# A change to a kernel

A Trainium2 kernel in raw Bass. Each change is traced through the code before it is run; then its result is given, and at the end why.

## The inputs

The reference program's inputs, by name, type and shape:

~~~text
x: float32 [4, 512, 128]
ctx_1024: float32 [4, 77, 128]
L0_ffn_gate_w: float32 [128, 8]
L0_ffn_bias: float32 [8]
L0_ffn_up_w: float32 [8, 128, 512]
L0_ffn_up_b: float32 [8, 512]
L0_ffn_down_w: float32 [8, 512, 128]
L0_ffn_down_b: float32 [8, 128]
L0_ffn_sw_up: float32 [128, 512]
L0_ffn_sb_up: float32 [512]
L0_ffn_sw_down: float32 [512, 128]
L0_ffn_sb_down: float32 [128]
~~~

## The kernel

This version passes the check below. Parts that the changes do not touch are left out, as marked.

~~~python
from contextlib import ExitStack
import concourse.bass as bass
from concourse import mybir
F32 = mybir.dt.float32
F16 = mybir.dt.float16
BF16 = mybir.dt.bfloat16
U32 = mybir.dt.uint32
ALU = mybir.AluOpType
ACT = mybir.ActivationFunctionType
AX_X = mybir.AxisListType.X
P = 128
B, S, H = 4, 512, 128
SMALL = 77
TILES = B * S // P
TPB = S // P
BLOCKS = 16
W = S // BLOCKS
STEPS = SMALL + BLOCKS - 1
# ... lines 19 to 22 left out
PER = 3
QS = -(-(SMALL + 1) // PER)
ABOVE = PER * QS - SMALL
GROUP = 32
# ... lines 27 to 37 left out
E, TOP = 8, 2
I = 4 * H
NCH = I // P
SLOTS = 2
Y_SLOTS = 4
HALVES = 2
ET = 2 * P
PARTS = ET // P
TILES_EACH = B * S // ET
CAPACITY = B * S + ET
PAD_ROW = E * CAPACITY
POOL_PATH = B - 1
# ... lines 50 to 55 stand in the diff
    with ExitStack() as stack:
        def sb(name, shape, dt=F32):
            return stack.enter_context(nc.sbuf_tensor(name, shape, dt))
        def sem(name):
            return stack.enter_context(nc.semaphore(name))
        banks = [stack.enter_context(nc.psum_tensor(f"bank{i}", [P, 512], F32)) for i in range(8)]
        arena_a = sb("arena_a", [P, STEPS * (W + 1)])
        arena_b = sb("arena_b", [P, max((STEPS + 1) * (W + 1), (B - 1) * NCH * S // 2)])
        arena_c = sb("arena_c", [P, STEPS * (W + 1)])
# ... lines 65 to 68 left out
        best = arena_c[0:LANES, :].rearrange("l (s w) -> l s w", w=W + 1)
# ... lines 70 to 79 left out
        x_sb = sb("x_sb", [P, TILES, H])
        ctx_sb = sb("ctx_sb", [SMALL, B, H])
        ident = sb("ident", [P, P])
        ones = sb("ones", [P, SMALL])
# ... lines 84 to 87 left out
        stats = sb("stats", [P, TILES, 6])
        mv = sb("mv", [P, TILES, 2])
        sd = sb("sd", [P, TILES])
        rstd = sb("rstd", [P, TILES])
        shift = sb("shift", [P, TILES])
        row_and_place = sb("row_and_place", [P, TILES, H + 2])
        y = row_and_place[:, :, 0:H]
        row_hi = row_and_place[:, :, 0:H // 2].bitcast(F16)
        row_lo = row_and_place[:, :, H // 2:H].bitcast(F16)
# ... lines 97 to 100 left out
        ctxsq = sb("ctxsq", [SMALL, H])
# ... lines 102 to 105 left out
        x2 = sb("x2", [P, TILES, H])
        padding = sb("padding", [P, PARTS, H + 2])
        def piece(n):
            return arena_d[:, n * I:(n + 1) * I] if n < D_PIECES else arena_g[:, (n - D_PIECES) * I:(n - D_PIECES + 1) * I]
        exits = arena_b[:, 0:PER * S].bitcast(F16).rearrange("p (k s) -> p k s", k=PER)
        def halves(arena, first, n=1):
            return arena[:, first * S // 2:(first + n) * S // 2].bitcast(F16)
        targets = [halves(arena_b, 2 * PER + k) for k in range(PER)]
        stays = [halves(arena_c, k) for k in range(PER)]
        lowered = [halves(arena_c, PER + k) for k in range(PER)]
        below = halves(arena_c, 2 * PER)
# ... lines 117 to 126 left out
        ctx_terms = sb("ctx_terms", [SMALL, TERMS, B, H], BF16)
        minus_small = sb("minus_small", [SMALL, SMALL], BF16)
        up_hi = sb("up_hi", [P, (E + 1) * I], F16)
        up_lo = sb("up_lo", [P, (E + 1) * I], F16)
        down_hi = sb("down_hi", [P, (E + 1) * I], F16)
        down_lo = sb("down_lo", [P, (E + 1) * I], F16)
# ... lines 133 to 137 left out
        up_bias = sb("up_bias", [P, E + 1, NCH])
        tile_bias = sb("tile_bias", [P, EXPERT_TILES, NCH])
        shared_b = sb("shared_b", [P, 1])
        gatesT = sb("gatesT", [P, TILES * E])
        same_token = sb("same_token", [P, TILES, E])
        logits = sb("logits", [P, TILES, E])
        score = sb("score", [P, TILES, E])
        score2 = sb("score2", [P, TILES, E])
        top = sb("top", [P, TOP, TILES])
        is_top = sb("is_top", [P, TILES, E])
        met = sb("met", [P, TILES, E])
        pick = sb("pick", [P, TOP, TILES, E])
        picked = sb("picked", [P, TILES, E], F16)
        denom = sb("denom", [P, TILES])
        part = sb("part", [P, TOP, TILES, E])
        gates = sb("gates", [P, TILES, E])
        not_earlier = sb("not_earlier", [P, P], F16)
        ones16 = sb("ones16", [P, P], F16)
        carry_on = [sb(f"carry_on{i}", [P, E, t1 - t0]) for i, (t0, t1) in enumerate(ROUTED)]
        first_row = sb("first_row", [P, len(ROUTED) + 1, E])
        thresholds = sb("thresholds", [P, E, TILES_EACH])
        tile_no = sb("tile_no", [P, EXPERT_TILES])
# ... lines 160 to 184 stand in the diff
                n *= m
            n = n // 2 if dt == F16 else n
            view = arena[:, start:start + n]
            view = view.bitcast(F16) if dt == F16 else view
            names = " ".join("abc"[:len(shape)])
            sizes = dict(zip("abc", shape))
            return view.rearrange(f"p ({names}) -> p {names}", **sizes), start + n
        x_flat = x_sb[:].rearrange("p n d -> p (n d)")
        result, at = within(x_flat, 0, (B, TPB, H))
        hid, at = within(arena_f, 0, (SLOTS, HALVES, I * PARTS // HALVES))
        hid_hi, at = within(arena_d, TILES * H, (SLOTS, HALVES, I * PARTS // HALVES), F16)
        shared_hi = [within(arena_b, b * NCH * S // 2, (NCH, S), F16)[0] for b in range(B - 1)]
        shared_hi.append(within(arena_f, 2 * B * S, (NCH, S), F16)[0])
        y_row, at = within(arena_d, at, (Y_SLOTS, PARTS, H))
        S_LAST = at
        xT, at = within(arena_a, TILES * P, (SLOTS, HALVES * ET), F16)
        x_row, at = within(arena_f, B * S, (ROW_HOMES, PARTS * (H + 2)))
        x_row = x_row.rearrange("p k (n d) -> p k n d", n=PARTS)
        hid_lo, at = within(arena_g, 0, (SLOTS, HALVES, I * PARTS // HALVES), F16)
# ... lines 204 to 209 left out
        row_and_place2, at = within(arena_c, 0, (TILES, H + 2))
        weight = row_and_place[:, :, H + 1], row_and_place2[:, :, H + 1]
        peak = sb("peak", [P, B, TPB])
        peak_eps = sb("peak_eps", [P, B, TPB])
        inv_peak = sb("inv_peak", [P, B, TPB])
        dist_dram = nc.dram_tensor("dist_dram", (DRAM_ROWS, PITCH), F32, kind="Internal")
        choice_dram = nc.dram_tensor("choice_dram", (DRAM_ROWS, CHOICE_PITCH), F16, kind="Internal")
        sorted_dram = nc.dram_tensor("sorted_dram", (PAD_ROW + ET, H + 2), F32, kind="Internal")
        expert_dram = nc.dram_tensor("expert_dram", (TOP * B * S, H), F32, kind="Internal")
# ... lines 219 to 226 left out
        pool_step = sem("pool_step")
# ... lines 228 to 293 left out
        route = sem("route")
# ... lines 295 to 297 left out
        gates_ready = sem("gates_ready")
        gatesT_in_psum = sem("gatesT_in_psum")
        gatesT_ready = sem("gatesT_ready")
        bias_cleared = sem("bias_cleared")
        bias_in = sem("bias_in")
        slots_ready = sem("slots_ready")
# ... lines 304 to 310 stand in the diff
        second_places = sem("second_places")
        second_in = [sem(f"second_in{b}") for b in range(B)]
        pool_held = sem("pool_held")
        path_by_pool = sem("path_by_pool")
        x_row_in = [sem(f"x_row_in{k}") for k in range(ROW_HOMES)]
        xT_in_psum = sem("xT_in_psum")
# ... lines 317 to 352 left out
        def batch_tiles(b):
            return slice(b * TPB, (b + 1) * TPB)
        def group_list(g):
            return list(range(g * TPB, (g + 1) * TPB))
        def skewed(dram, s0, s1):
            return bass.AP(tensor=dram, offset=(PAD + s0 - (BLOCKS - 1)) * PITCH + B * S - W,
                           ap=[[PITCH - W, LANES], [PITCH, s1 - s0], [1, W]])
        def matrix_rows(dram, r0, r1, b0=0, b1=B, c0=0, c1=S):
            return bass.AP(tensor=dram, offset=(PAD + r0 + BLOCKS * b0) * PITCH + (B - 1 - b0) * S + c0,
# ... lines 362 to 364 left out
        def skewed_choice(s0, s1):
            return bass.AP(tensor=choice_dram, offset=(PAD + s0 - (BLOCKS - 1)) * CHOICE_PITCH + CHOICE_PITCH - 2 * W,
                           ap=[[CHOICE_PITCH - 2 * W, LANES], [CHOICE_PITCH, s1 - s0], [1, 2 * W]])
        def choice_rows(b, q0, q1):
            return bass.AP(tensor=choice_dram,
                           offset=(PAD + PER * q0 - ABOVE + BLOCKS * b) * CHOICE_PITCH + (B - 1 - b) * 2 * S,
                           ap=[[PER * CHOICE_PITCH, q1 - q0], [CHOICE_PITCH, PER], [1, 2 * S]])
        above_first = bass.AP(tensor=choice_dram, offset=(PAD - ABOVE) * CHOICE_PITCH + (B - 1) * 2 * S,
# ... lines 373 to 378 left out
        def read_results(engine, k):
            for b in range(B):
                first = k * B * S + b * S
# ... lines 382 to 388 left out
        def summed(n):
            return banks[n // TPB][:, n % TPB * H:(n % TPB + 1) * H]
        def walk(engine, b, meet):
            at, kept, word = [slice(0, 1)], 0, slice(0, 1)
            for n in range(1, QS):
                q = QS - n
                bits = engine.value_load(exits[b * GROUP + q:b * GROUP + q + 1, 0, word].bitcast(mybir.dt.uint16))
                column = bits & (2 * S - 2)
                word = bass.ds(column, 1)
                at.append(bass.ds(column, 1))
# ... lines 399 to 409 left out
        def _(sp):
# ... lines 411 to 413 left out
            for r0 in (-PAD, SMALL):
                sp.dma_start(matrix_rows(dist_dram, r0, r0 + PAD), big[:].unsqueeze(1).to_broadcast([PAD, B, S])
# ... lines 416 to 421 left out
            for k, (s0, s1) in enumerate(zip(DIST_BOUNDS, DIST_BOUNDS[1:])):
# ... lines 423 to 429 left out
            for e in range(E + 1):
                sp.dma_start(piece(2 * e), up_w[e] if e < E else sw_up).then_inc(stage_ld[e], 16)
                sp.dma_start(piece(2 * e + 1).rearrange("p (c d) -> p c d", d=H),
# ... lines 433 to 446 left out
            sp.wait_ge(choice_out[1], 16)
            read_rows(sp, 1, range(B))
            ship(2)
            ship(3)
            for k in (2, 3):
# ... lines 452 to 458 stand in the diff
                rows = sorted_dram.ap()[first, :].rearrange("(p n) d -> p n d", n=PARTS)
                sp.dma_start(rows, padding[:]).then_inc(pads_out, 16)
            sp.wait_ge(ffn_const_ready, 1)
            pad(slice(PAD_ROW, PAD_ROW + ET))
            for b in range(B):
                if b:
                    sp.wait_ge(row_lo_ready, b)
                else:
                    sp.wait_ge(row_lo_by_pool, 1)
                sp.dma_start(row_and_place2[:, batch_tiles(b), 0:H], row_and_place[:, batch_tiles(b), 0:H]
                             ).then_inc(second_in[b], 16)
            sp.wait_ge(ends_ready, 1)
# ... lines 471 to 479 stand in the diff
                load(j, j % ROW_HOMES)
                if j == ROW_HOMES:
                    sp.wait_ge(bias_cleared, 1)
                if j >= ROW_HOMES and j < ROW_HOMES + TILES:
                    t = j - ROW_HOMES
                    sp.dma_start(bias_of_tile[t * E:(t + 1) * E, t * H:(t + 1) * H], down_b).then_inc(bias_in, 16)
            for k in range(Y_SLOTS):
                sp.wait_ge(y_row_out[k], 16 * PARTS * len(range(k, EXPERT_TILES, Y_SLOTS)))
# ... lines 488 to 493 left out
        def _(pool):
            pool.memset(ident[:], 0.0).then_inc(pool_step, 1)
            pool.memset(ones[:], 1.0)
            pool.memset(eps[:], EPS)
            pool.wait_ge(pool_step, 1)
            pool.affine_select(out=ident[:], in_=ident[:], compare_op=ALU.not_equal, fill=1.0, base=0,
                               pattern=[[-1, P]], channel_multiplier=1).then_inc(const_ready, 1)
# ... lines 501 to 503 left out
            pool.memset(ends[:], 0.0).then_inc(pool_step, 1)
            pool.wait_ge(pool_step, 2)
            pool.affine_select(out=ends[:], in_=ends[:], compare_op=ALU.not_equal, fill=1.0, base=1 - BLOCKS,
                               pattern=[[-BLOCKS, B]], channel_multiplier=1).then_inc(pads_ready, 1)
# ... lines 508 to 510 left out
            pool.memset(of_batch[:, B - 1:B], -1.0).then_inc(pool_step, 1)
            pool.iota(columns[:], pattern=[[2, S]], base=1 - LOW, channel_multiplier=0,
                      allow_small_or_imprecise_dtypes=True)
            pool.wait_ge(pool_step, 3)
            pool.affine_select(out=own_q[:], in_=own_q[:], compare_op=ALU.not_equal, fill=1.0, base=0,
                               pattern=[[-GROUP, B], [-1, QS]], channel_multiplier=1)
            pool.affine_select(out=own_row[:], in_=own_row[:], compare_op=ALU.not_equal, fill=1.0, base=2,
                               pattern=[[-PER * GROUP, B], [-1, SMALL + 6]], channel_multiplier=PER)
            pool.affine_select(out=of_batch[:], in_=of_batch[:], compare_op=ALU.is_ge, fill=0.0, base=0,
                               pattern=[[-GROUP, B]], channel_multiplier=1).then_inc(pool_step, 1)
            pool.wait_ge(pool_step, 4)
            pool.affine_select(out=of_batch[:], in_=of_batch[:], compare_op=ALU.is_ge, fill=0.0, base=GROUP - 1,
                               pattern=[[GROUP, B]], channel_multiplier=-1)
            pool.tensor_tensor(own_q[:, 0:2], own_q[:, 0:2], own_q[:, 2:4], ALU.add)
            pool.tensor_tensor(own_row[:, 0:2], own_row[:, 0:2], own_row[:, 2:4], ALU.add).then_inc(pool_step, 1)
            pool.wait_ge(pool_step, 5)
            pool.tensor_tensor(own_q[:, 0], own_q[:, 0], own_q[:, 1], ALU.add)
            pool.tensor_tensor(own_row[:, 0], own_row[:, 0], own_row[:, 1], ALU.add).then_inc(walk_const_ready, 1)
# ... lines 529 to 533 left out
            pool.memset(ones16[:], 1.0)
            for kept in carry_on:
                pool.memset(kept[:], 1.0)
            pool.iota(thresholds[:], pattern=[[CAPACITY, E], [ET, TILES_EACH]], base=0, channel_multiplier=0,
                      allow_small_or_imprecise_dtypes=True)
            pool.iota(first_row[:, 0], pattern=[[CAPACITY, E]], base=0, channel_multiplier=0,
# ... lines 540 to 547 stand in the diff
            pool.memset(same_token[:, :, 0], 0.0)
            pool.iota(padding[:, :, H].bitcast(U32), pattern=[[0, PARTS]], base=TOP * B * S, channel_multiplier=0)
            pool.affine_select(out=ident16[:], in_=ident16[:], compare_op=ALU.not_equal, fill=1.0, base=0,
                               pattern=[[-1, P]], channel_multiplier=1)
            pool.affine_select(out=not_earlier[:], in_=not_earlier[:], compare_op=ALU.is_ge, fill=-1.0, base=-1,
                               pattern=[[1, P]], channel_multiplier=-1).then_inc(ffn_const_ready, 1)
            pool.affine_select(out=scale_up[:], in_=scale_up[:], compare_op=ALU.not_equal, fill=WSCALE, base=0,
                               pattern=[[-1, P]], channel_multiplier=1)
            pool.affine_select(out=minus_one[:], in_=minus_one[:], compare_op=ALU.not_equal, fill=-1.0, base=0,
                               pattern=[[-1, P]], channel_multiplier=1).then_inc(split_const_ready, 1)
            pool.wait_ge(small_hi, 1)
            pool.tensor_tensor(gate_lo[:], gate_ld[:], gate_hi[:], ALU.subtract).then_inc(weights_ready, 1)
# ... lines 560 to 562 left out
            def meet(q, column):
                group = slice(GROUP, 2 * GROUP)
                return pool.tensor_copy(met_at[group, q, :].unsqueeze(2), exits[group, :, column])
# ... lines 566 to 572 left out
            pool.tensor_tensor(held[:, POOL_PATH], held[:, POOL_PATH], columns[0:SMALL], ALU.subtract).then_inc(pool_held, 1)
            pool.wait_ge(pool_held, 2)
            pool.tensor_scalar(on_path[:, POOL_PATH], held[:, POOL_PATH], 0.0, None, ALU.is_equal).then_inc(path_by_pool, 1)
            pool.iota(row_and_place2[:, :, H].bitcast(U32), pattern=[[P, TILES]], base=B * S, channel_multiplier=1
                      ).then_inc(second_places, 1)
            pool.wait_ge(row_hi_ready, 1)
            pool.tensor_tensor(row_lo[:, batch_tiles(0)], y2[:, batch_tiles(0), :], row_hi[:, batch_tiles(0)], ALU.subtract
# ... lines 580 to 597 stand in the diff
                    place_of = x_row[:, j % ROW_HOMES, n, H:H + 1].bitcast(U32)
                    pool.indirect_dma_start(
                        out=expert_dram.ap(), in_=y_row[:, j % Y_SLOTS, n, :], in_offset=None,
                        out_offset=bass.IndirectOffsetOnAxis(ap=place_of, axis=0),
                        bounds_check=TOP * B * S - 1, oob_is_err=False
                    ).then_inc(y_row_out[j % Y_SLOTS], 16)
        @block.scalar
        def _(act):
# ... lines 606 to 629 left out
            act.activation(up_bias[:].rearrange("p e c -> p (e c)"), banks[0][:, 0:(E + 1) * NCH], ACT.Copy
# ... lines 631 to 633 left out
            for n in range(2 * (E + 1) + 1):
                if n < 2 * (E + 1):
                    hi = up_hi if n % 2 == 0 else down_hi
                    act.wait_ge(stage_ld[n // 2], 32)
                    act.activation(hi[:, n // 2 * I:(n // 2 + 1) * I], piece(n), ACT.Copy, scale=WSCALE
                                   ).then_inc(halves_hi, 1)
                if n:
                    lo = up_lo if n % 2 == 1 else down_lo
                    act.wait_ge(rest_in_psum, n)
                    act.activation(lo[:, (n - 1) // 2 * I:((n - 1) // 2 + 1) * I], banks[SPLIT_BANKS[(n - 1) % 2]][:],
# ... lines 644 to 653 left out
            def keep(to, row, a, scale, done):
                act.activation(to.rearrange("p (k c) -> p k c", c=W), row_choice[:, row, :, a, :], ACT.Copy, scale=scale
                               ).then_inc(done, 1)
# ... lines 657 to 661 left out
            def meet(q, column):
                group = slice(0, GROUP)
                return act.activation(met_at[group, q, :].unsqueeze(2), exits[group, :, column], ACT.Copy)
# ... lines 665 to 682 left out
            def high_rows(g):
                act.wait_ge(y2_ready, TPB * (g + 1))
# ... lines 685 to 709 left out
            def shared():
# ... lines 711 to 714 left out
                for n in range(B * NCH):
# ... lines 716 to 719 left out
                    act.activation(shared_g[:, n % 2, :], banks[S_UP_BANKS[n % 2]][:], ACT.Gelu,
                                   bias=up_bias[:, E, n % NCH:n % NCH + 1], scale=1.0 / WSCALE).then_inc(s_gelu_done, 1)
# ... lines 722 to 724 left out
                    if n == NCH - 1:
                        act.wait_ge(gatesT_in_psum, 1)
                        act.activation(gatesT[:], banks[GATES_BANK][:, 0:TILES * E], ACT.Copy).then_inc(gatesT_ready, 1)
# ... lines 728 to 761 left out
            for k in range(Y_SLOTS):
                act.wait_ge(y_row_out[k], 16 * PARTS * len(range(k, EXPERT_TILES, Y_SLOTS)))
# ... lines 764 to 770 left out
        def _(pe):
# ... lines 772 to 776 left out
            for b in range(B + 1):
                if b < B:
                    for n in range(TPB):
                        pe.wait_ge(y_ready, b * TPB + n + 1)
# ... lines 781 to 825 left out
            for end in range(2):
                o = banks[BOUNDS_BANK][0:SMALL, end * B:(end + 1) * B]
                for k in range(PER):
                    first = 2 + end + ABOVE - k
# ... lines 830 to 847 left out
            def ask_gate(g):
                pe.wait_ge(y2T_lo_ready, g + 1)
                for n, t in enumerate(group_list(g)):
                    cols = slice(t * P, (t + 1) * P)
# ... lines 852 to 856 left out
            def count_rows(i):
                t0, t1 = ROUTED[i]
                n = E * (t1 - t0)
                pe.wait_ge(picked_ready, i + 1)
                chosen = picked[:, t0:t1].rearrange("p n e -> p e n")
# ... lines 862 to 881 left out
            def shared_up(b, c):
# ... lines 883 to 887 left out
                w = slice(E * I + c * P, E * I + (c + 1) * P)
                t = slice(b * S, (b + 1) * S)
                three_passes(banks[S_UP_BANKS[n % 2]][:], up_hi[:, w], up_lo[:, w], yT_hi[:, t], yT_lo[:, t],
                             True, True).then_inc(s_up_done, 1)
            def shared_down(b):
# ... lines 893 to 897 left out
                for c in range(NCH):
                    w = slice(E * I + c * P, E * I + (c + 1) * P)
# ... lines 900 to 902 left out
            def shared():
                for b in range(B + 2):
                    if b < B:
                        for c in range(NCH):
                            shared_up(b, c)
                            if b == 0 and c == 1:
                                count_rows(1)
                    if b == 0:
                        pe.wait_ge(gates_ready, 1)
                        pe.transpose(banks[GATES_BANK][:, 0:TILES * E], gates[:].rearrange("p n e -> p (n e)"), ident[:]
# ... lines 913 to 919 stand in the diff
                for half in range(HALVES):
                    for n in range(PARTS):
                        mm = pe.matmul(banks[XT_BANKS[k]][:, half * ET + n * P:half * ET + (n + 1) * P],
                                       x_row[:, home, n, half * H // 2:(half + 1) * H // 2].bitcast(F16), ident16[:],
# ... lines 924 to 945 stand in the diff
                                          down_hi[:, w], down_lo[:, w], c == 0, c == NCH - 1)
                mm.then_inc(y_done, 1)
            shared()
            pe.wait_ge(accT_ready, B)
            for j in range(SLOTS):
                turn(j, j)
            for j in range(EXPERT_TILES + SLOTS):
                if j >= SLOTS:
                    down(j - SLOTS, j % SLOTS)
                if j < EXPERT_TILES:
                    up(j, j % SLOTS)
                if j + SLOTS < EXPERT_TILES:
                    turn(j + SLOTS, j % SLOTS)
            pe.wait_ge(gelu_done, EXPERT_TILES * HALVES)
            pe.wait_ge(gatesT_ready, 1)
            pe.wait_ge(bias_in, 16 * TILES)
# ... lines 962 to 965 left out
            for b in range(B):
                pe.wait_ge(by_token_in[b], 16 * TOP)
                for k in range(TOP):
                    mm = pe.matmul(banks[b][:], ident[:], by_token[k][:, b * S:(b + 1) * S], start=False,
                                   stop=k == TOP - 1)
                mm.then_inc(total_in_psum, 1)
        @block.vector
        def _(dve):
            def norm_stats(src, tiles, done, stats_sem, var_sem):
                for n in tiles:
                    ins = dve.bn_stats(stats[:, n, :], src(n))
                ins.then_inc(stats_sem, 1)
                dve.wait_ge(stats_sem, done + 1)
                for n in tiles:
                    ins = dve.bn_aggr(mv[:, n, :], stats[:, n, :])
                ins.then_inc(var_sem, 1)
            def norm_apply(src, b, sd_sem, rstd_sem, y_sem):
# ... lines 983 to 986 left out
                for n in range(b * TPB, (b + 1) * TPB):
                    ins = dve.tensor_scalar(y[:, n, :], src[:, n, :], mv[:, n, 0:1], rstd[:, n:n + 1],
                                            ALU.subtract, ALU.mult)
                    if y_sem is y_ready:
                        ins.then_inc(y_sem, 1)
                if y_sem is not y_ready:
                    ins.then_inc(y_sem, 1)
            for b in range(B + 1):
                if b < B:
                    dve.wait_ge(x_in[b], 16)
                    norm_stats(lambda n: x_sb[:, n, :], range(b * TPB, (b + 1) * TPB), b, stats_ready, var_ready)
# ... lines 998 to 1000 left out
            for b in range(B):
                dve.wait_ge(d2_in_psum, b + 1)
                dve.tensor_scalar(dist[:, b, :], banks[4 + b][0:SMALL, :], aa[:, b:b + 1], 0.0, ALU.add, ALU.max
                                  ).then_inc(d2_ready, 1)
            dve.wait_ge(pads_ready, 1)
            dve.tensor_reduce(end_lane[:], ends[:], AX_X, ALU.max).then_inc(lanes_ready, 1)
            dve.wait_ge(lanes_ready, 1)
            dve.tensor_scalar(dsk[:, :, 0], best[:, :, 0], end_lane[:, 0:1], None, ALU.mult).then_inc(lanes_ready, 1)
            dve.tensor_scalar(cost[:, 0, 0:1], end_lane[:, 0:1], -BIG, BIG, ALU.mult, ALU.add
# ... lines 1010 to 1012 left out
            for s in range(STEPS):
# ... lines 1014 to 1024 left out
                dve.tensor_tensor_scan(cost[:, s + 1, :], best[:, s, :], dsk[:, s, :], edge[:, s % 2:s % 2 + 1],
                                       ALU.min, ALU.add).then_inc(cost_ready, 1)
# ... lines 1027 to 1030 left out
            def lift(row, src, to, done):
                dve.wait_ge(lowered_ready, row)
                dve.tensor_tensor(below, src, lowered[row], ALU.add).then_inc(table_step, 1)
                dve.wait_ge(table_step, done + 1)
                dve.tensor_tensor(below[:, 1:S], below[:, 1:S], src[:, 0:S - 1], ALU.max).then_inc(table_step, 1)
                dve.wait_ge(table_step, done + 2)
# ... lines 1037 to 1060 left out
            for n in range(1, QS):
                q = QS - n
                bits = dve.value_load(exits[2 * GROUP + q:2 * GROUP + q + 1, 0, word].bitcast(mybir.dt.uint16))
                column = bits & (2 * S - 2)
# ... lines 1065 to 1070 left out
                if n == 6:
                    dve.wait_ge(table_step, 9)
                    dve.tensor_tensor(below, reach[2], lowered[2], ALU.add).then_inc(table_step, 1)
# ... lines 1074 to 1093 left out
            dve.tensor_tensor(met_own[back], banks[WALK_BANK][back, 0:QS * PER].rearrange("p (q k) -> p k q", k=PER),
                              own(back), ALU.mult).then_inc(met_step, 1)
            dve.wait_ge(met_step, 2)
            dve.tensor_reduce(met_sum[:], met_own[:], AX_X, ALU.add).then_inc(met_step, 1)
            dve.wait_ge(met_step, 3)
            dve.tensor_tensor(met_batch[:], met_sum[:].unsqueeze(2).to_broadcast([P, PER, B]),
                              of_batch[:].unsqueeze(1).to_broadcast([P, PER, B]), ALU.mult).then_inc(met_ready, 1)
# ... lines 1101 to 1107 left out
            def trace(b):
                dve.wait_ge(held_ready, b + 1)
                dve.tensor_tensor(on_path[:, b], held[:, b], columns[0:SMALL], ALU.is_equal).then_inc(on_path_ready, 1)
# ... lines 1111 to 1114 left out
            def rest_stats(g):
                for t in group_list(g)[2:]:
                    ins = dve.bn_stats(stats[:, t, :], summed(t))
                ins.then_inc(stats2_ready, 1)
                dve.wait_ge(stats2_ready, g + 1)
                for t in group_list(g):
                    ins = dve.bn_aggr(mv[:, t, :], stats[:, t, :])
                ins.then_inc(var2_ready, 1)
            def low_rows(g):
                dve.wait_ge(row_hi_ready, g + 1)
                dve.tensor_tensor(row_lo[:, batch_tiles(g)], y2[:, batch_tiles(g), :], row_hi[:, batch_tiles(g)],
                                  ALU.subtract).then_inc(row_lo_ready, 1)
# ... lines 1127 to 1133 left out
            def turned_low(g):
                dve.wait_ge(y2T_hi_ready, g + 1)
                dve.tensor_tensor(tiles_of_yT(yT_lo, g), banks[4 + g][:].rearrange("p (b t) -> p b t", t=P),
                                  tiles_of_yT(yT_hi, g), ALU.subtract).then_inc(y2T_lo_ready, 1)
            def per_tile(v):
                return v.unsqueeze(2).to_broadcast([P, v.shape[1], E])
            def each_tile(v, n):
                return v.unsqueeze(2).to_broadcast([P, E, n])
            steps = [0]
            def routed(ins, meanwhile=None):
                steps[0] += 1
                ins.then_inc(route, 1)
                if meanwhile:
                    meanwhile()
                dve.wait_ge(route, steps[0])
            def flat(v):
                return v.rearrange("p n e -> p (n e)")
            def keep_logits(g):
                t = batch_tiles(g)
                dve.wait_ge(logits_in_psum, g + 1)
                return dve.scalar_tensor_tensor(
                    logits[:, t], banks[4 + g][:, 0:TPB * E].rearrange("p (n e) -> p n e", e=E), 1.0 / WSCALE,
                    gate_b_sb[:].unsqueeze(1).to_broadcast([P, TPB, E]), ALU.mult, ALU.add)
            def choose(i):
                t = slice(*ROUTED[i])
                dve.wait_ge(score_ready, i + 1)
                for k, sc in enumerate((score, score2)):
                    routed(dve.tensor_reduce(top[:, k, t], sc[:, t], AX_X, ALU.max))
                    routed(dve.tensor_tensor(is_top[:, t], sc[:, t], per_tile(top[:, k, t]), ALU.is_equal))
                    routed(dve.tensor_tensor_scan(flat(met[:, t]), flat(same_token[:, t]), flat(is_top[:, t]), 0.0,
                                                  ALU.mult, ALU.add))
                    routed(dve.scalar_tensor_tensor(pick[:, k, t], met[:, t], 1.0, is_top[:, t], ALU.is_equal, ALU.mult))
                    if k == 0:
                        routed(dve.scalar_tensor_tensor(score2[:, t], pick[:, 0, t], -4.0, score[:, t],
                                                        ALU.mult, ALU.add))
                dve.tensor_tensor(picked[:, t], pick[:, 0, t], pick[:, 1, t], ALU.add).then_inc(picked_ready, 1)
                routed(dve.scalar_tensor_tensor(denom[:, t], top[:, 0, t], 1e-6, top[:, 1, t], ALU.add, ALU.add))
                routed(dve.reciprocal(denom[:, t], denom[:, t]))
                for k in range(TOP):
                    dve.tensor_tensor(weight[k][:, t], top[:, k, t], denom[:, t], ALU.mult)
            def place_rows(i):
                t0, t1 = ROUTED[i]
                t, n = slice(t0, t1), t1 - t0
                o = banks[RANK_BANKS[i]]
                dve.wait_ge(ranks_in_psum, i + 1)
                routed(dve.tensor_tensor_scan(running[i][:].rearrange("p e n -> p (e n)"),
                                              carry_on[i][:].rearrange("p e n -> p (e n)"),
                                              o[:, E * n:2 * E * n], 0.0, ALU.mult, ALU.add))
                routed(dve.tensor_tensor(offset[i][:], o[:, 0:E * n].rearrange("p (e n) -> p e n", e=E), running[i][:],
                                         ALU.add),
                       lambda: dve.tensor_tensor(first_row[:, i + 1], first_row[:, i], running[i][:, :, n - 1], ALU.add
                                                 ).then_inc(aside_ready, 1))
                routed(dve.tensor_tensor(place[:, t].rearrange("p n e -> p e n"), each_tile(first_row[:, i], n),
                                         offset[i][:], ALU.add))
                routed(dve.tensor_tensor(part[:, 0, t], pick[:, 0, t], place[:, t], ALU.mult),
                       lambda: dve.tensor_tensor(part[:, 1, t], pick[:, 1, t], place[:, t], ALU.mult
                                                 ).then_inc(aside_ready, 1))
                with nc.allow_low_precision(reason="one whole number and zeros"):
                    for k in range(TOP):
                        if k:
                            dve.wait_ge(aside_ready, 2 * (i + 1))
                        dve.tensor_reduce(slot[:, k, t], part[:, k, t], AX_X, ALU.add).then_inc(slots_ready, 1)
# ... lines 1196 to 1212 left out
            keep_logits(0).then_inc(logits_ready, 1)
            rest_stats(3)
            choose(0)
            place_rows(0)
            spread(3)
            for g in range(1, B):
# ... lines 1219 to 1227 stand in the diff
            def shared_half(n):
                b, c = n // NCH, n % NCH
                if cast_by_dve(n):
                    dve.wait_ge(s_gelu_done, n + 1)
                    dve.tensor_copy(shared_hi[b][:, c, :], shared_g[:, n % 2, :]).then_inc(s_hi_by_dve, 1)
                    dve.wait_ge(s_hi_by_dve, n // 3)
                else:
                    dve.wait_ge(s_hi_ready, casts_by_act(n))
                dve.tensor_tensor(shared_lo[b][:, c, :], shared_g[:, n % 2, :], shared_hi[b][:, c, :], ALU.subtract
# ... lines 1237 to 1243 stand in the diff
            for k in range(TOP):
                routed(dve.scalar_tensor_tensor(part[:, k], pick[:, k], WSCALE, per_tile(weight[k]),
# ... lines 1246 to 1277 stand in the diff
                    shared_half(13 + c)
            def keep_turned(j, k):
                dve.wait_ge(xT_in_psum, j + 1)
                dve.tensor_copy(xT[:, k, :], banks[XT_BANKS[k]][:]).then_inc(xT_by_dve, 1)
            def hid_halves(j, k):
                for m in range(HALVES):
# ... lines 1284 to 1286 left out
                    dve.tensor_tensor(hid_lo[:, k, m, :], hid[:, k, m, :], hid_hi[:, k, m, :], ALU.subtract
# ... lines 1288 to 1290 left out
            for j in range(EXPERT_TILES):
                hid_halves(j, j % SLOTS)
                if j + SLOTS < EXPERT_TILES and j % 2 == 0:
                    keep_turned(j + SLOTS, j % SLOTS)
            def find_peak(b):
                dve.wait_ge(total_in_psum, b + 1)
                dve.tensor_reduce(peak[:, b, :], banks[b][:].rearrange("p (n d) -> p n d", d=H), AX_X, ALU.max,
                                  apply_absolute_value=True).then_inc(peak_ready, 1)
                dve.wait_ge(peak_ready, b + 1)
                dve.tensor_scalar(peak_eps[:, b, :], peak[:, b, :], 1e-6 * WSCALE / OUT_SCALE, None, ALU.add
# ... lines 1301 to 1303 left out
            def add_x2(b):
                dve.wait_ge(scaled_by_act, b + 1)
                dve.tensor_tensor(result[:, b], result[:, b], x2[:, batch_tiles(b), :], ALU.add).then_inc(result_ready, 1)
# ... lines 1307 to 1313 left out
def kernel(**inputs):
# ... lines 1315 to 1323 left out
    args.append(nc.dram_tensor("out_0", (B, S, H), F32, kind="ExternalOutput").ap())
# ... lines 1325 to 1327 left out
~~~

## The check

Each version is built for the chip and then run in the instruction-level simulator with its race detector on. The run must end, and the outputs must be finite and agree with the reference within bounds. A version can fail by a data race, a semaphore race, a deadlock, NaN or inf, wrong values, a read of memory that it has not written, or a refusal by the build. The simulator fills memory that was never written with NaN and refuses most reads of bytes that still belong to an earlier tile.

## Change 1, to the kernel above

~~~diff
--- before.py
+++ after.py
@@ -50,6 +50,8 @@
 ROW_HOMES = 6
 ROUTED = (0, TPB), (TPB, TILES)
 EXPERT_TILES = (TOP * B * S + E * (ET - 1)) // ET
+EARLY_BATCHES = B - 1
+FULL_FIRST = -(-(TOP * EARLY_BATCHES * S - E * (ET - 1)) // ET)
 WSCALE = 256.0
 OUT_SCALE = 0.1
 def build(nc, x, ctx_in, gate_w, gate_b, up_w, up_b, down_w, down_b, sw_up, sb_up, sw_down, sb_down, out):
@@ -160,25 +162,31 @@
         running = [sb(f"running{i}", [P, E, t1 - t0]) for i, (t0, t1) in enumerate(ROUTED)]
         offset = [sb(f"offset{i}", [P, E, t1 - t0]) for i, (t0, t1) in enumerate(ROUTED)]
         exceeds = sb("exceeds", [P, E, TILES_EACH])
-        tiles_of = sb("tiles_of", [P, E])
-        tiles_upto = sb("tiles_upto", [P, E])
-        tiles_before = sb("tiles_before", [P, E])
+        full = sb("full", [P, E, TILES_EACH])
+        full_upto = sb("full_upto", [P, E, TILES_EACH])
+        rest_upto = sb("rest_upto", [P, E, TILES_EACH])
+        ones_each = sb("ones_each", [P, E * TILES_EACH])
+        turn_of = sb("turn_of", [P, E, TILES_EACH])
+        row_from_pad = sb("row_from_pad", [P, E, TILES_EACH])
+        column_of = sb("column_of", [P, E, TILES_EACH])
+        own_turn = sb("own_turn", [P, 1])
+        early_full = sb("early_full", [P, E])
+        found = sb("found", [P, E * TILES_EACH])
+        found2 = sb("found2", [P, E * TILES_EACH])
         place = sb("place", [P, TILES, E])
         slot = sb("slot", [P, TOP, TILES], U32)
-        unused = sb("unused", [P, E])
         end_row = sb("end_row", [1, E], U32)
-        skipped = sb("skipped", [1, EXPERT_TILES, E])
-        tile_row_f = sb("tile_row_f", [1, EXPERT_TILES])
-        tile_row = sb("tile_row", [1, EXPERT_TILES], U32)
-        past = sb("past", [P, EXPERT_TILES, E])
-        started = sb("started", [P, EXPERT_TILES, E])
-        tile_expert_f = sb("tile_expert_f", [1, EXPERT_TILES])
-        tile_expert = sb("tile_expert", [1, EXPERT_TILES], U32)
+        tile_row_f = sb("tile_row_f", [EXPERT_TILES, 1])
+        tile_row = sb("tile_row", [EXPERT_TILES, 1], U32)
+        tile_column = sb("tile_column", [EXPERT_TILES, 1], U32)
+        of_expert = sb("of_expert", [P, EXPERT_TILES, E])
+        biased = sb("biased", [P, EXPERT_TILES, E])
         yT_hi = arena_a[:, 0:TILES * P // 2].bitcast(F16)
         yT_lo = arena_a[:, TILES * P // 2:TILES * P].bitcast(F16)
         by_token = arena_b[:, 0:TILES * H], arena_c[:, 0:TILES * H]
         accT = arena_d[:, 0:B * S]
         bias_of_tile = arena_a[:, 0:TILES * H]
+        at_turn = arena_c[:, TILES * (H + 2):TILES * (H + 2) + EXPERT_TILES * TILES_EACH]
         def within(arena, start, shape, dt=F32):
             n = 1
             for m in shape:
@@ -304,7 +312,8 @@
         ends_ready = sem("ends_ready")
         table_ready = sem("table_ready")
         pads_out = sem("pads_out")
-        scattered = sem("scattered")
+        early_scattered = sem("early_scattered")
+        late_scattered = sem("late_scattered")
         row_hi_ready = sem("row_hi_ready")
         row_lo_by_pool = sem("row_lo_by_pool")
         row_lo_ready = sem("row_lo_ready")
@@ -452,7 +461,7 @@
                 sp.wait_ge(choice_out[k], 16)
                 read_rows(sp, k, range(B // 2))
             def load(j, k):
-                first = sp.value_load(tile_row[0:1, j:j + 1], min_val=0, max_val=PAD_ROW)
+                first = sp.value_load(tile_row[j:j + 1, 0:1], min_val=0, max_val=PAD_ROW)
                 sp.dma_start(x_row[:, k], sorted_dram.ap()[bass.ds(first, ET), :].rearrange("(p n) d -> p n d", n=PARTS)
                              ).then_inc(x_row_in[k], 16)
             def pad(first):
@@ -471,9 +480,11 @@
             for e in range(E):
                 pad(bass.ds(sp.value_load(end_row[0:1, e:e + 1], min_val=0, max_val=PAD_ROW - ET), ET))
             sp.wait_ge(table_ready, 2)
-            sp.wait_ge(pads_out, 16 * (E + 1))
-            sp.wait_ge(scattered, 16 * TOP * TILES)
+            sp.wait_ge(early_scattered, 16 * TOP * EARLY_BATCHES * TPB)
             for j in range(EXPERT_TILES):
+                if j == FULL_FIRST:
+                    sp.wait_ge(pads_out, 16 * (E + 1))
+                    sp.wait_ge(late_scattered, 16 * TOP * (B - EARLY_BATCHES) * TPB)
                 if j >= ROW_HOMES:
                     done = j - ROW_HOMES
                     sp.wait_ge(y_row_out[done % Y_SLOTS], 16 * PARTS * (done // Y_SLOTS + 1))
@@ -540,8 +551,15 @@
                       allow_small_or_imprecise_dtypes=True)
             pool.iota(row_and_place[:, :, H].bitcast(U32), pattern=[[P, TILES]], base=0, channel_multiplier=1)
             pool.memset(ident16[:], 0.0)
-            pool.iota(tile_no[:], pattern=[[1, EXPERT_TILES]], base=0, channel_multiplier=0,
-                      allow_small_or_imprecise_dtypes=True).then_inc(pool_step, 1)
+            pool.iota(tile_no[:], pattern=[[1, EXPERT_TILES]], base=1, channel_multiplier=0,
+                      allow_small_or_imprecise_dtypes=True)
+            pool.iota(row_from_pad[:], pattern=[[CAPACITY, E], [ET, TILES_EACH]], base=-PAD_ROW, channel_multiplier=0,
+                      allow_small_or_imprecise_dtypes=True)
+            pool.iota(column_of[:], pattern=[[I, E], [0, TILES_EACH]], base=0, channel_multiplier=0,
+                      allow_small_or_imprecise_dtypes=True)
+            pool.iota(own_turn[:], pattern=[[0, 1]], base=1, channel_multiplier=1,
+                      allow_small_or_imprecise_dtypes=True)
+            pool.memset(ones_each[:], 1.0).then_inc(pool_step, 1)
             pool.wait_ge(pool_step, 6)
             for kept in carry_on:
                 pool.memset(kept[:, :, 0], 0.0)
@@ -580,18 +598,25 @@
                                ).then_inc(row_lo_by_pool, 1)
             pool.wait_ge(second_places, 1)
             pool.wait_ge(row_lo_by_pool, 1)
-            for i, (t0, t1) in enumerate(ROUTED):
-                for k, src in enumerate((row_and_place, row_and_place2)):
-                    pool.wait_ge(slots_ready, TOP * i + k + 1)
-                    for t in range(t0, t1):
-                        if k and t % TPB == 0:
-                            pool.wait_ge(second_in[t // TPB], 16)
-                        elif t and t % TPB == 0:
-                            pool.wait_ge(row_lo_ready, t // TPB)
-                        pool.indirect_dma_start(
-                            out=sorted_dram.ap(), in_=src[:, t, :], in_offset=None,
-                            out_offset=bass.IndirectOffsetOnAxis(ap=slot[:, k, t:t + 1], axis=0)
-                        ).then_inc(scattered, 16)
+            def scatter(k, tiles, done):
+                for t in tiles:
+                    if k and t % TPB == 0:
+                        pool.wait_ge(second_in[t // TPB], 16)
+                    elif t and t % TPB == 0:
+                        pool.wait_ge(row_lo_ready, t // TPB)
+                    src = row_and_place2 if k else row_and_place
+                    pool.indirect_dma_start(
+                        out=sorted_dram.ap(), in_=src[:, t, :], in_offset=None,
+                        out_offset=bass.IndirectOffsetOnAxis(ap=slot[:, k, t:t + 1], axis=0)
+                    ).then_inc(done, 16)
+            for k in range(TOP):
+                pool.wait_ge(slots_ready, k + 1)
+                scatter(k, range(TPB), early_scattered)
+            for k in range(TOP):
+                pool.wait_ge(slots_ready, TOP + k + 1)
+                scatter(k, range(TPB, EARLY_BATCHES * TPB), early_scattered)
+            for k in range(TOP):
+                scatter(k, range(EARLY_BATCHES * TPB, TILES), late_scattered)
             for j in range(EXPERT_TILES):
                 pool.wait_ge(y_row_ready, j + 1)
                 for n in range(PARTS):
@@ -913,7 +938,7 @@
                                      ).then_inc(gatesT_in_psum, 1)
                     if b >= 2:
                         shared_down(b - 2)
-            expert_reg = [pe.alloc_register(f"expert{k}") for k in range(SLOTS)]
+            column_reg = [pe.alloc_register(f"column{k}") for k in range(SLOTS)]
             def turn(j, k):
                 home = j % ROW_HOMES
                 pe.wait_ge(x_row_in[home], (j // ROW_HOMES + 1) * 16)
@@ -924,22 +949,22 @@
                                        start=True, stop=True)
                 mm.then_inc(xT_in_psum, 1)
             def up(j, k):
-                pe.reg_load(expert_reg[k], tile_expert[0:1, j:j + 1])
-                e = pe.snap(expert_reg[k], min_val=0, max_val=E - 1)
+                pe.reg_load(column_reg[k], tile_column[j:j + 1, 0:1])
+                first = pe.snap(column_reg[k], min_val=0, max_val=(E - 1) * I)
                 pe.wait_ge(xT_by_act if j % 2 else xT_by_dve, j // 2 + 1)
                 for m in range(HALVES):
                     for q in range(NCH // HALVES):
                         c = m * (NCH // HALVES) + q
                         o = banks[UP_BANK + HALVES * k + m][:, q * ET:(q + 1) * ET]
-                        w = bass.ds(e * I + c * P, P)
+                        w = bass.ds(first + c * P, P)
                         mm = three_passes(o, up_hi[:, w], up_lo[:, w], xT[:, k, 0:ET], xT[:, k, ET:2 * ET], True, True)
                     mm.then_inc(up_done, 1)
             def down(j, k):
-                e = pe.snap(expert_reg[k], min_val=0, max_val=E - 1)
+                first = pe.snap(column_reg[k], min_val=0, max_val=(E - 1) * I)
                 pe.wait_ge(hid_ready, j * HALVES + HALVES)
                 for n in range(PARTS):
                     for c in range(NCH):
-                        w = bass.ds(e * I + c * P, P)
+                        w = bass.ds(first + c * P, P)
                         m, q = c // (NCH // HALVES), c % (NCH // HALVES)
                         h = slice(q * ET + n * P, q * ET + (n + 1) * P)
                         mm = three_passes(banks[Y_BANKS[k]][:, n * H:(n + 1) * H], hid_hi[:, k, m, h], hid_lo[:, k, m, h],
@@ -1219,9 +1244,9 @@
                 turned_low(g)
                 ins = keep_logits(g)
             ins.then_inc(logits_ready, 1)
+            low_rows(1)
             choose(1)
             place_rows(1)
-            low_rows(1)
             dve.tensor_copy(end_row[:], first_row[0:1, len(ROUTED)]).then_inc(ends_ready, 1)
             low_rows(2)
             low_rows(3)
@@ -1237,7 +1262,8 @@
                                   ).then_inc(s_hid_ready, 1)
             def every_tile(v):
                 return v.unsqueeze(1).to_broadcast([P, EXPERT_TILES, E])
-            tile_nos = tile_no[:].unsqueeze(2).to_broadcast([P, EXPERT_TILES, E])
+            def all_of(v):
+                return v[:].rearrange("p e i -> p (e i)")
             dve.wait_ge(slots_ready, TOP * len(ROUTED))
             shared_half(0)
             shared_half(1)
@@ -1246,32 +1272,44 @@
                                                 ALU.mult, ALU.mult))
             dve.tensor_tensor(gates[:], part[:, 0], part[:, 1], ALU.add).then_inc(gates_ready, 1)
             shared_half(2)
+            early_end = running[1][:, :, EARLY_BATCHES * TPB - TPB - 1]
+            early_rows = first_row[:, 1]
             routed(dve.tensor_tensor(exceeds[:], each_tile(first_row[:, len(ROUTED)], TILES_EACH), thresholds[:],
                                      ALU.is_gt), lambda: shared_half(3))
-            routed(dve.tensor_reduce(tiles_of[:], exceeds[:], AX_X, ALU.add), lambda: shared_half(4))
-            routed(dve.tensor_tensor_scan(tiles_upto[:], ones[:, 0:E], tiles_of[:], 0.0, ALU.mult, ALU.add),
-                   lambda: dve.tensor_scalar(unused[:], tiles_of[:], -float(ET), float(CAPACITY), ALU.mult, ALU.add))
-            routed(dve.tensor_tensor(past[:], every_tile(tiles_upto[:]), tile_nos, ALU.is_le),
+            routed(dve.tensor_tensor(early_full[:], early_rows, early_end, ALU.add), lambda: shared_half(4))
+            routed(dve.scalar_tensor_tensor(full[:], each_tile(early_full[:], TILES_EACH), 1.0 - ET, thresholds[:],
+                                            ALU.add, ALU.is_gt))
+            dve.tensor_tensor_scan(all_of(full_upto), ones_each[:], all_of(full), 0.0, ALU.mult, ALU.add)
+            routed(dve.tensor_tensor(exceeds[:], exceeds[:], full[:], ALU.subtract))
+            routed(dve.tensor_tensor_scan(all_of(rest_upto), ones_each[:], all_of(exceeds), 0.0, ALU.mult, ALU.add),
                    lambda: shared_half(5))
-            routed(dve.tensor_tensor(tiles_before[:], tiles_upto[:], tiles_of[:], ALU.subtract),
-                   lambda: shared_half(6))
-            routed(dve.tensor_tensor(skipped[:], past[0:1], unused[0:1].unsqueeze(1).to_broadcast([1, EXPERT_TILES, E]),
-                                     ALU.mult), lambda: shared_half(7))
-            routed(dve.tensor_reduce(tile_expert_f[:], past[0:1], AX_X, ALU.add), lambda: shared_half(8))
-            routed(dve.tensor_reduce(tile_row_f[:], skipped[:], AX_X, ALU.add),
-                   lambda: dve.tensor_scalar(tile_expert[:], tile_expert_f[:], float(E - 1), None, ALU.min
-                                             ).then_inc(table_ready, 1))
-            routed(dve.scalar_tensor_tensor(tile_row_f[:], tile_no[0:1], float(ET), tile_row_f[:], ALU.mult, ALU.add),
-                   lambda: shared_half(9))
-            dve.tensor_scalar(tile_row[:], tile_row_f[:], float(PAD_ROW), None, ALU.min).then_inc(table_ready, 1)
-            shared_half(10)
-            routed(dve.tensor_tensor(started[:], every_tile(tiles_before[:]), tile_nos, ALU.is_le),
-                   lambda: shared_half(11))
-            routed(dve.tensor_tensor(started[:], started[:], past[:], ALU.subtract), lambda: shared_half(12))
+            dve.tensor_tensor(full[:], full[:], full_upto[:], ALU.mult)
+            routed(dve.scalar_tensor_tensor(rest_upto[:], rest_upto[:], full_upto[:, E - 1, TILES_EACH - 1:TILES_EACH],
+                                            exceeds[:], ALU.add, ALU.mult))
+            routed(dve.tensor_tensor(turn_of[:], rest_upto[:], full[:], ALU.add), lambda: shared_half(6))
+            rows = slice(0, EXPERT_TILES)
+            dve.scalar_tensor_tensor(found2[rows], all_of(turn_of)[rows], own_turn[rows, 0:1], all_of(column_of)[rows],
+                                     ALU.is_equal, ALU.mult)
+            routed(dve.scalar_tensor_tensor(found[rows], all_of(turn_of)[rows], own_turn[rows, 0:1],
+                                            all_of(row_from_pad)[rows], ALU.is_equal, ALU.mult))
+            with nc.allow_low_precision(reason="one whole number and zeros"):
+                dve.tensor_reduce(tile_column[:], found2[rows], AX_X, ALU.add).then_inc(table_ready, 1)
+                routed(dve.tensor_reduce(tile_row_f[:], found[rows], AX_X, ALU.add))
+            dve.tensor_scalar(tile_row[:], tile_row_f[:], float(PAD_ROW), None, ALU.add).then_inc(table_ready, 1)
+            shared_half(7)
+            shared_half(8)
+            turns = at_turn.rearrange("p (j i) -> p j i", i=TILES_EACH)
+            for e in range(E):
+                routed(dve.tensor_tensor(turns, turn_of[:, e].unsqueeze(1).to_broadcast([P, EXPERT_TILES, TILES_EACH]),
+                                         tile_no[:].unsqueeze(2).to_broadcast([P, EXPERT_TILES, TILES_EACH]), ALU.is_equal))
+                routed(dve.tensor_reduce(of_expert[:, :, e], turns, AX_X, ALU.add))
+                if e % 2 and e < E - 1:
+                    shared_half(9 + e // 2)
+            shared_half(12)
             dve.wait_ge(up_bias_ready, 1)
             for c in range(NCH):
-                routed(dve.tensor_tensor(past[:], started[:], every_tile(up_bias[:, 0:E, c]), ALU.mult))
-                ins = dve.tensor_reduce(tile_bias[:, :, c], past[:], AX_X, ALU.add)
+                routed(dve.tensor_tensor(biased[:], of_expert[:], every_tile(up_bias[:, 0:E, c]), ALU.mult))
+                ins = dve.tensor_reduce(tile_bias[:, :, c], biased[:], AX_X, ALU.add)
                 ins.then_inc(tile_bias_ready, 1)
                 dve.wait_ge(tile_bias_ready, c + 1)
                 if c < NCH - 1:
~~~

### Trace

1. Hunks in order.
 - Constants: `EARLY_BATCHES`, `FULL_FIRST`.
 - Buffers: ten table buffers leave; `full`, `full_upto`, `rest_upto`, `turn_of`, `found` and others arrive. `tile_row` becomes a column over partitions. `at_turn` is a view of `arena_c`.
 - Semaphores: `scattered` splits into `early_scattered` and `late_scattered`.
 - SP: `load` reads `tile_row[j:j+1, 0:1]`; the waits on `pads_out` and the late scatters move to `j == FULL_FIRST`.
 - Pool: new iotas, `tile_no` base 1, and a new scatter order.
 - PE: a column offset register replaces the expert register.
 - DVE: `low_rows(1)` moves before `choose(1)`; the tile table is rebuilt.

2. Constants. ET=256, TILES_EACH=8, CAPACITY=2304, PAD_ROW=18432, EXPERT_TILES=(4096+2040)//256=23. FULL_FIRST is the ceiling of (3072-2040)/256, which is 5. Eight experts share 3072 early rows and each leaves at most 255 outside a full tile, so at least 1032 rows lie in full tiles, hence at least 5 tiles. The bound holds for any routing.

3. Is `full` right? ROUTED[1] is tiles 4 to 15, and `early_end` takes index 12-4-1=7, which is tile 11, the last of batch 2. `early_full` is `first_row[:, 1]` plus that count: the end of expert e's early rows. `early_full + 1 - 256 > threshold` is exactly `early_full >= threshold + 256`. Places rise with the token tile through `running`, so rows below `early_full` belong to batches 0 to 2. The formula selects only tiles whose 256 rows are all early.

4. Turn numbers. `full_upto` is an inclusive count over the flattened (e, i), so full tiles get turns 1, 2, ... The remainder `exceeds - full` gets its own count plus `full_upto[:, E - 1, 7:8]`, the total. Each tile in use thus has one turn, at most 23. For j=0 the full tile with turn 1 matches `own_turn` = 1 on partition 0; partition 22 holds 23. The row is `row_from_pad` + 18432; with no match it is 18432, the pad region. The column is e*512, or 0 with no match. Pad rows carry place 4096, above `bounds_check=TOP * B * S - 1`, so they are dropped whichever expert is used. All values are whole and below 2^24, exact in fp32.

5. Same-engine hazards on DVE. The scan into `full_upto` has no increment. Is it complete before `full * full_upto`? Two `routed` instructions follow it, each incrementing `route` and waited for. The Trainium skill states the VectorE queue is strict FIFO and that a semaphore or one intervening DVE op removes the stale read, so two waited later ops cover it. The in-place `full` product comes after its readers were waited for. It is followed by the routed `rest_upto` update, whose wait precedes `turn_of`. `found2` precedes the routed `found`, and both reductions follow that wait. `turns` is rewritten only after the routed reduction that reads it.

6. Operand legality. `own_turn[rows, 0:1]` and `full_upto[:, E - 1, 7:8]` are [P,1] fp32 scalars; all SBUF operands of the new DVE instructions start at partition 0. The U32 reduction into `tile_column` sits under `allow_low_precision`, as `slot` does. [23,64] reduces to [23,1], matching the shape.

7. Are the new constants written first? `row_from_pad`, `column_of`, `own_turn` and `ones_each` are written by Pool before `pool_step` reaches 6, and later Pool work increments `ffn_const_ready`. SP's wait on it is printed; what orders DVE and PE behind these writes is in omitted lines. `thresholds` and `tile_no` come from the same Pool stretch, and DVE reads the new ones after those chains.

8. `at_turn`. It covers columns 2080 to 2264 of `arena_c`, which has 92*33=3036. `row_and_place2` and `by_token[1]` end at 2080 and 2048; `below` ends at 1792. The printed `best` covers the range but belongs to the scans, long finished on DVE. Omitted views of `arena_c` cannot be checked. A 1024-word `shared_lo` batch would not fit in the 956 words left.

9. Space. Dropped: about 2704 bytes per partition. Added: nine 256-byte buffers, two of 736 bytes and a few small ones, about 3824. Growth is near 1.1 KiB; the total cannot be formed from the printed lines.

10. Scatter counts. Early: 2*4 + 2*8 = 24 DMAs, 384 = 16*2*3*4. Late: 8 DMAs, 128 = 16*2*1*4. Each wait asks for the full final value, so no partial fill can satisfy it. Gates: k=0 at t=4, 8, 12 waits `row_lo_ready` 1, 2, 3; k=1 at t=0, 4, 8, 12 waits `second_in[0..3]`. `slots_ready` 4 is already met before the late group.

11. Can a load race with late scatters or pads in DRAM? Loads j=0..4 read full early tiles only. Late rows are at or beyond `early_full`, and pads start at `end_row`, later still; the byte ranges are disjoint. Indirect writes name all of `sorted_dram`; could whole-tensor tracking flag the pair? The earlier version already runs `pad(bass.ds(...))` on SP unordered with Pool scatters into the same tensor and passes, so real rows must be compared. From j=5 the two waits order everything.

12. What else did the moved waits protect? Loads write `x_row` in `arena_f`. They still wait for `table_ready` 2, which DVE raises after `low_rows(3)`, so y2 readers on DVE are done. Late scatters read `row_and_place`, `row_and_place2` and `slot`. `by_token[1]` reuses `arena_c` only after every `y_row_out`, which includes tiles loaded past the `late_scattered` wait. No overwrite is exposed.

13. PE. `reg_load` of `tile_column` in `up(0)` follows `turn(0)`, which waits `x_row_in`, from an SP load after `table_ready` 2; both table increments are covered. The largest column is 3584+384+128=4096, within 9*512. `down(j)` runs before `up(j + 2)` reloads its register, so the value is still right.

14. Deadlock through `low_rows(1)`? It now needs `row_hi_ready` 2 before `choose(1)`. `logits_ready` is incremented first, so ACT's scores can go on. ACT's calls to `high_rows` are left out; printed, it waits only on `y2_ready`. PE's `count_rows(1)` waits for `choose(1)`, which matters only if `high_rows(1)` followed late shared work, and no printed line puts it there.

15. `shared_half` order: 0 to 8 in line, 9, 10, 11 at e=1, 3, 5, then 12, then 13 + c. All consecutive, one each. SP at j=5 waits on Pool scatters whose inputs SP issued earlier, so no cycle arises.

16. Bias: `of_expert[:, j, e]` is 1 where a tile of e has turn j+1, matching `tile_no` base 1; unused turns give zero bias on dropped rows.

17. Weighing: no fault is found. The riskiest access is the load of tiles 0 to 4 beside late scatters, closed by `1.0 - ET ... ALU.is_gt` with FULL_FIRST=5. Residual risk lies in the omitted `high_rows` calls, arena views and the space total. The forecast is a pass.

Verdict before the run: it passes the check (chance of passing: 85 in 100).

### Result

The version passed the check. It also gave the right result on a Trainium2 chip.

## Why change 1 passed

A near version failed with a data race:

~~~text
RaceCondition: Single-core race (core 0)
READ(full) without proper synchronization with prior op WRITE(full) which is DVE instruction #685, but this READ is only synchronized with DVE instructions through #684.
Prior Instruction I-7049 : DVE TensorTensor out=[dt.float32@full_set:[[64, 128], [1, 64]]] in=[dt.float32@full_set:[[64, 128], [1, 64]], dt.float32@full_upto_set:[[64, 128], [1, 64]]] op=AluOpType.mult 
Current Instruction I-7051 : DVE TensorTensor wait:S[route]>=38 out=[dt.float32@turn_of_set:[[64, 128], [1, 64]]] in=[dt.float32@rest_upto_set:[[64, 128], [1, 64]], dt.float32@full_set:[[64, 128], [1, 64]]] op=AluOpType.add  update:S[route]++1
~~~

From that version to this one:

~~~diff
--- before.py
+++ after.py
@@ -1280,20 +1280,20 @@
             routed(dve.scalar_tensor_tensor(full[:], each_tile(early_full[:], TILES_EACH), 1.0 - ET, thresholds[:],
                                             ALU.add, ALU.is_gt))
-            routed(dve.tensor_tensor(exceeds[:], exceeds[:], full[:], ALU.subtract),
-                   lambda: dve.tensor_tensor_scan(all_of(full_upto), ones_each[:], all_of(full), 0.0, ALU.mult, ALU.add))
+            dve.tensor_tensor_scan(all_of(full_upto), ones_each[:], all_of(full), 0.0, ALU.mult, ALU.add)
+            routed(dve.tensor_tensor(exceeds[:], exceeds[:], full[:], ALU.subtract))
             routed(dve.tensor_tensor_scan(all_of(rest_upto), ones_each[:], all_of(exceeds), 0.0, ALU.mult, ALU.add),
                    lambda: shared_half(5))
+            dve.tensor_tensor(full[:], full[:], full_upto[:], ALU.mult)
             routed(dve.scalar_tensor_tensor(rest_upto[:], rest_upto[:], full_upto[:, E - 1, TILES_EACH - 1:TILES_EACH],
-                                            exceeds[:], ALU.add, ALU.mult),
-                   lambda: dve.tensor_tensor(full[:], full[:], full_upto[:], ALU.mult))
+                                            exceeds[:], ALU.add, ALU.mult))
             routed(dve.tensor_tensor(turn_of[:], rest_upto[:], full[:], ALU.add), lambda: shared_half(6))
             rows = slice(0, EXPERT_TILES)
+            dve.scalar_tensor_tensor(found2[rows], all_of(turn_of)[rows], own_turn[rows, 0:1], all_of(column_of)[rows],
+                                     ALU.is_equal, ALU.mult)
             routed(dve.scalar_tensor_tensor(found[rows], all_of(turn_of)[rows], own_turn[rows, 0:1],
-                                            all_of(row_from_pad)[rows], ALU.is_equal, ALU.mult),
-                   lambda: dve.scalar_tensor_tensor(found2[rows], all_of(turn_of)[rows], own_turn[rows, 0:1],
-                                                    all_of(column_of)[rows], ALU.is_equal, ALU.mult))
+                                            all_of(row_from_pad)[rows], ALU.is_equal, ALU.mult))
             with nc.allow_low_precision(reason="one whole number and zeros"):
-                routed(dve.tensor_reduce(tile_row_f[:], found[rows], AX_X, ALU.add),
-                       lambda: dve.tensor_reduce(tile_column[:], found2[rows], AX_X, ALU.add).then_inc(table_ready, 1))
+                dve.tensor_reduce(tile_column[:], found2[rows], AX_X, ALU.add).then_inc(table_ready, 1)
+                routed(dve.tensor_reduce(tile_row_f[:], found[rows], AX_X, ALU.add))
             dve.tensor_scalar(tile_row[:], tile_row_f[:], float(PAD_ROW), None, ALU.add).then_inc(table_ready, 1)
             shared_half(7)
~~~

The write that the message names is the in-place product that feeds `turn_of`. In this version `dve.tensor_tensor(full[:], full[:], full_upto[:], ALU.mult)` is issued before the routed `rest_upto` update. `routed` attaches `ins.then_inc(route, 1)` and then runs `dve.wait_ge(route, steps[0])`, so the wait ahead of `turn_of` covers the product as well.

In the near version the product was the `meanwhile` of that same update. It was issued after the instruction that increments and before the wait. The message shows this exactly: `WRITE(full)` is DVE instruction #685, and the reader I-7051, waiting on `S[route]>=38`, is synchronized only "through #684".

The deciding rule comes from the message together with `routed`: the wait covers DVE instructions up to the one that increments, not one issued after it. The Trainium skill's Vector engine page agrees that a same-engine read-after-write needs more than queue order.

The moved `found2` line has the same form. As a lambda in the near version it likely left the `tile_column` reduction reading uncovered data; the message names only `full`. No chip result of the near version is given.

The early loads stay clear of late scatters by `1.0 - ET` with `ALU.is_gt` and by `FULL_FIRST`, which is 5.

The trace in hindsight. The forecast was right. Step 5 decided it: "followed by the routed `rest_upto` update, whose wait precedes `turn_of`" is the line the near version lacked, and its `found2` remark is also correct.

Step 1 is false in "ten table buffers leave". Eleven declarations are removed, but `tile_row_f` and `tile_row` return reshaped, so nine names leave.

The other numbers recount correctly: 384 and 128, 2704 and 3824 bytes, columns 2080 to 2264, largest column end 4096.

Steps 7, 8, 9, 12 and 14 rested partly on left-out lines: DVE's and PE's constant waits, other `arena_c` views, the space total, the home of `y2`, and the `high_rows` calls. The pass settles these doubts for the checked run.

To carry over. When a DVE helper increments, runs a side instruction and then waits, check whether a later reader needs that side instruction's output: issue it before the incrementing instruction, or have a later increment and wait cover it.
